# A change to a kernel

A Trainium2 kernel in raw Bass. Each change is traced through the code before it is run; then its result is given, and at the end why.

## The inputs

From the reference program:

~~~python
kernel_name = 'mk_conv_seq_d1_conv_nhwc192_e599f2'
_drawn_inputs = setup_inputs
def setup_inputs(seed: int = 0):
    np.random.seed(seed)
    _w = jnp.asarray
    def _rec_inputs():
        import jax
        import jax.numpy as jnp
        _gk = jax.random.key(seed)
        x = 7.572e-06 + 1 * jax.random.normal(jax.random.fold_in(_gk, 1), (16, 56, 56, 192), jnp.float32)
        return x
    x = _rec_inputs()
    def _L0_conv_setup():
        import jax, jax.numpy as jnp
        import numpy as np
        WS = 7
        SHIFT = 3
        NH = 6
        def layernorm(x, w, b, eps=1e-05):
            mu = jnp.mean(x, axis=-1, keepdims=True)
            var = jnp.var(x, axis=-1, keepdims=True)
            return (x - mu) * jax.lax.rsqrt(var + eps) * w + b
        key = jax.random.key(seed)
        ks = jax.random.split(key, 8)
        B, H, W, C = (16, 56, 56, 192)
        hid = 4 * C
        s = lambda k, shape, fan: jax.random.normal(k, shape, jnp.float32) * fan ** (-0.5)
        return {'x': jax.random.normal(ks[0], (B, H, W, C), jnp.float32), 'ln1_w': jnp.ones((C,), jnp.float32), 'ln1_b': jnp.zeros((C,), jnp.float32), 'qkv_w': s(ks[1], (C, 3 * C), C), 'qkv_b': jnp.zeros((3 * C,), jnp.float32), 'proj_w': s(ks[2], (C, C), C), 'proj_b': jnp.zeros((C,), jnp.float32), 'ln2_w': jnp.ones((C,), jnp.float32), 'ln2_b': jnp.zeros((C,), jnp.float32), 'mlp_w1': s(ks[3], (C, hid), C), 'mlp_b1': jnp.zeros((hid,), jnp.float32), 'mlp_w2': s(ks[4], (hid, C), hid), 'mlp_b2': jnp.zeros((C,), jnp.float32)}
    _L0_conv_all = _L0_conv_setup()
    _L0_conv_in = {k: v for k, v in _L0_conv_all.items() if k in ('ln1_w', 'ln1_b', 'qkv_w', 'qkv_b', 'proj_w', 'proj_b', 'ln2_w', 'ln2_b', 'mlp_w1', 'mlp_b1', 'mlp_w2', 'mlp_b2', )}
    del _L0_conv_all
    return {
        "x": x,
        "L0_conv_ln1_w": _L0_conv_in["ln1_w"],
        "L0_conv_ln1_b": _L0_conv_in["ln1_b"],
        "L0_conv_qkv_w": _L0_conv_in["qkv_w"],
        "L0_conv_qkv_b": _L0_conv_in["qkv_b"],
        "L0_conv_proj_w": _L0_conv_in["proj_w"],
        "L0_conv_proj_b": _L0_conv_in["proj_b"],
        "L0_conv_ln2_w": _L0_conv_in["ln2_w"],
        "L0_conv_ln2_b": _L0_conv_in["ln2_b"],
        "L0_conv_mlp_w1": _L0_conv_in["mlp_w1"],
        "L0_conv_mlp_b1": _L0_conv_in["mlp_b1"],
        "L0_conv_mlp_w2": _L0_conv_in["mlp_w2"],
        "L0_conv_mlp_b2": _L0_conv_in["mlp_b2"],
    }
def setup_inputs(seed=0):
    import zlib
    import numpy as np
    out = dict(_drawn_inputs(seed))
    spreads = {'L0_conv_ln1_w': (1.0, 0.2),
     'L0_conv_ln1_b': (0.0, 0.1),
     'L0_conv_qkv_b': (0.0, 0.1),
     'L0_conv_proj_b': (0.0, 0.1),
     'L0_conv_ln2_w': (1.0, 0.2),
     'L0_conv_ln2_b': (0.0, 0.1),
     'L0_conv_mlp_b1': (0.0, 0.1),
     'L0_conv_mlp_b2': (0.0, 0.1)}
    factors = {}
    for name, (base, spread) in spreads.items():
        noise = np.random.default_rng([zlib.crc32(name.encode()), seed]).standard_normal(out[name].shape)
        drawn = base * np.exp(spread * noise) if base else spread * noise
        out[name] = jnp.asarray(drawn.astype(out[name].dtype))
    for name, factor in factors.items():
        out[name] = (out[name] * factor).astype(out[name].dtype)
    return out
~~~

## The kernel

This version passes the check below. Parts that the changes do not touch are left out, as marked.

~~~python
from contextlib import ExitStack
import numpy as np
import concourse.bass as bass
from concourse import mybir
ALU = mybir.AluOpType
ACT = mybir.ActivationFunctionType
AX = mybir.AxisListType
F32 = mybir.dt.float32
F32R = mybir.dt.float32r
IMAGES, SIDE, C = 16, 56, 192
WS, SHIFT, HEADS = 7, 3, 6
HD = C // HEADS
TOK = WS * WS
ROWS_W = SIDE // WS
GROUPS = IMAGES * ROWS_W
WIN = ROWS_W
PAIRS = WIN // 2
EVEN = TOK + 1
N = WIN * EVEN
WIDE = 64
M = WIN * TOK
COLS = WIN * WIDE
HID = 4 * C
KC = HID // 128
# ... lines 25 to 30 stand in the diff
    with ExitStack() as ctx:
        def sb(name, shape, dt=F32):
            return ctx.enter_context(nc.sbuf_tensor(name, shape, dt))
        def sem(name):
            return ctx.enter_context(nc.semaphore(name))
        ident = sb("ident", [128, 128])
        raw = sb("raw", [128, 2, HID])
        wqkv = sb("wqkv", [128, 4, 3 * C], F32R)
        wproj = sb("wproj", [128, 4, C], F32R)
        w1 = sb("w1", [128, 4, HID], F32R)
        w2 = sb("w2", [128, KC, 4, 128], F32R)
        lnw = sb("lnw", [128, 2, 2])
        lnb = sb("lnb", [128, 2, 2])
        bias = sb("bias", [128, 5 + KC])
        biasf = sb("biasf", [128, 5 + KC])
        projb = sb("projb", [128, C])
        b2 = sb("b2", [128, 2])
        twice = sb("twice", [128, B])
        mhalf = sb("mhalf", [128, PAIRS])
        eps = sb("eps", [128, PAIRS])
        xin = sb("xin", [128, 2, PAIRS, C])
        xb = sb("xb", [128, PAIRS, C])
        st1 = sb("st1", [128, PAIRS, 6])
        mv1 = sb("mv1", [128, PAIRS, 2])
        ve1 = sb("ve1", [128, PAIRS])
        rs1 = sb("rs1", [128, PAIRS])
        z1 = sb("z1", [128, PAIRS, C])
        zh1 = sb("zh1", [128, 2, COLS], F32R)
        zl1 = sb("zl1", [128, COLS], F32R)
        qA = sb("qA", [128, N + WIDE - EVEN])
        qB = sb("qB", [64, N + WIDE - EVEN])
        kA = sb("kA", [128, WIN, 4, TOK])
        kB = sb("kB", [64, WIN, 2, TOK])
        vd = sb("vd", [128, PAIRS, 3, 2, 2, HD])
        prob = sb("prob", [128, PAIRS, HEADS, 64])
        mx = sb("mx", [128, PAIRS, HEADS])
        psum_row = sb("psum_row", [128, PAIRS, HEADS])
        rcp = sb("rcp", [128, PAIRS, HEADS])
        pt = sb("pt", [128, PAIRS, 3, 2, TOK])
        oh = sb("oh", [128, 2, COLS], F32R)
        ol = sb("ol", [128, COLS], F32R)
# ... lines 72 to 77 left out
        zh2 = sb("zh2", [128, 2, M], F32R)
        zl2 = sb("zl2", [128, M], F32R)
        g = sb("g", [128, KC, M])
        gh = sb("gh", [128, KC, M], F32R)
        gl = sb("gl", [128, KC, M], F32R)
# ... lines 83 to 85 left out
        ps = ctx.enter_context(nc.psum_tensor("ps", [128, 8, 512], F32))
        QK = (0, 1, 6)
        V = 3
        S = (5, 2, 0, 1)
        T2 = 6
        H = (5, 2, 7, 6, 3, 4)
        Y = (5, 2)
        TY = (5, 2)
        T1 = 3
        TP = (0, 1, 7, 6)
        PV = (0, 1)
        PROJ = (3, 7)
        consts_loaded = sem("consts_loaded")
        raw_loaded = sem("raw_loaded")
        ident_ready = sem("ident_ready")
        twice_ready = sem("twice_ready")
        raw_scaled = sem("raw_scaled")
        w_hi = sem("w_hi")
        w_lo = sem("w_lo")
        bias_mm = sem("bias_mm")
        bias_ready = sem("bias_ready")
        zeroed = sem("zeroed")
        pads_ready = sem("pads_ready")
        x_loaded = [sem("x_loaded0"), sem("x_loaded1")]
        stored = [sem("stored0"), sem("stored1")]
        bn1, mv1_done, ve1_done, rs1_done, z1_done = map(sem, ("bn1", "mv1_done", "ve1_done", "rs1_done", "z1_done"))
        bn2, mv2_done, ve2_done, rs2_done, z2_done = map(sem, ("bn2", "mv2_done", "ve2_done", "rs2_done", "z2_done"))
        xb_done = sem("xb_done")
        t1_done, zh1_done, zl1_done = map(sem, ("t1_done", "zh1_done", "zl1_done"))
        t2_done, zh2_done, zl2_done = map(sem, ("t2_done", "zh2_done", "zl2_done"))
        qk_done = sem("qk_done")
        v_done = sem("v_done")
        qk_ready = sem("qk_ready")
        v_ready = sem("v_ready")
        s_done = sem("s_done")
        smax = sem("smax")
        s_sub = sem("s_sub")
# ... lines 123 to 129 stand in the diff
        spare_done = sem("spare_done")
        oh_ready = sem("oh_ready")
        ol_ready = sem("ol_ready")
        proj_done = sem("proj_done")
        x2_done = sem("x2_done")
# ... lines 135 to 141 stand in the diff
        yo_done = sem("yo_done")
        def wait(eng, s, per_group, group, k):
            v = group * per_group + k
            if not isinstance(v, int) or v > 0:
                eng.wait_ge(s, v)
        def pair_of(buf, pair):
# ... lines 148 to 153 stand in the diff
            for w in range(WIN):
                at = 64 * (w % 2)
                for c0, nc_ in (((WS * w + SHIFT, WS),) if w < WIN - 1 else ((WS * w + SHIFT, WS - SHIFT), (0, SHIFT))):
                    for r0, nr in ((top, WS - SHIFT), (low, SHIFT)):
                        yield at, nr * nc_, w // 2, (r0 + c0) * C, [[SIDE * C, nr], [C, nc_], [1, C]]
                        at += nr * nc_
        def iterations(eng, body, last=GROUPS - 4):
            for i in range(3):
                body(i, i % 2)
            with eng.Fori(0, (last - 2) // 2) as j:
                body(j * 2 + 3, 1)
                body(j * 2 + 4, 0)
            for i in range(last + 1, GROUPS + 1):
                body(i, i % 2)
        def attends(i):
            return not isinstance(i, int) or i < GROUPS
        def feeds(i):
# ... lines 171 to 176 stand in the diff
        block = ctx.enter_context(nc.Block())
        @block.sync
        def _(sp):
            nload = 0
            def const(dst, src):
                nonlocal nload
                sp.dma_start(dst, src).then_inc(consts_loaded, 16)
                nload += 1
            def column(v, lo, n):
                return bass.AP(v.tensor, v.offset + lo, [[1, n], [1, 1]])
            def row(v):
                return bass.AP(v.tensor, v.offset, [[0, 128], [1, C]])
            def load_x(g_row, win_row, parity):
                for p0, np_, pair, off, ap in moves(g_row, win_row):
                    sp.dma_start(xin[p0:p0 + np_, parity, pair, :], bass.AP(x.tensor, off, ap))\
                      .then_inc(x_loaded[parity], 16)
            def load_raw(w, segments):
                at = 0
                for lo, hi in segments:
                    cols = slice(at, at + hi - lo)
                    at += hi - lo
                    sp.dma_start(raw[:, 0, cols], w[0:A, lo:hi]).then_inc(raw_loaded, 16)
                    sp.dma_start(raw[0:B, 1, cols], w[A:C, lo:hi]).then_inc(raw_loaded, 16)
                    sp.dma_start(raw[B:128, 1, cols], w[A:C, lo:hi]).then_inc(raw_loaded, 16)
            sp.wait_ge(zeroed, 2)
            for n, (w, b) in enumerate(((ln1_w, ln1_b), (ln2_w, ln2_b))):
                for src, dst in ((w, lnw), (b, lnb)):
                    const(dst[:, n, 0:1], column(src, 0, A))
                    const(dst[0:B, n, 1:2], column(src, A, B))
                    const(dst[B:128, n, 1:2], column(src, A, B))
            for t, lo, p0, n in ((0, 0, 0, 128), (1, C, 0, 128), (2, A, 0, 64), (2, C + A, 64, 64),
                                 (3, 2 * C, 0, 128), (4, 2 * C + A, 0, 64)):
                const(bias[p0:p0 + n, t:t + 1], column(qkv_b, lo, n))
            for k in range(KC):
                const(bias[:, 5 + k:6 + k], column(mlp_b1, 128 * k, 128))
# ... lines 212 to 225 left out
            sp.dma_start(raw[:, :, :].rearrange("p a n -> p (a n)")[:, 0:KC * C]
                         .rearrange("p (k n) -> p k n", n=C),
                         mlp_w2.rearrange("(k p) n -> p k n", p=128)).then_inc(raw_loaded, 16)
            def body(i, parity):
# ... lines 230 to 234 left out
                if feeds(i):
                    prev = i - 1
                    wait(sp, yo_done, 2, prev, 2)
                    for p0, np_, pair, off, ap in moves(prev // ROWS_W, prev % ROWS_W):
                        sp.dma_start(bass.AP(out.tensor, off, ap), yo[p0:p0 + np_, 1 - parity, pair, :])\
# ... lines 240 to 244 left out
        def _(pool):
# ... lines 246 to 249 left out
            for n in range(2):
                pool.wait_ge(twice_ready, n + 1)
                pool.affine_select(out=twice[:, :], in_=twice[:, :], compare_op=ALU.not_equal, fill=1.0, base=-B * n,
                                   pattern=[[-1, B]], channel_multiplier=1).then_inc(twice_ready, 1)
            pool.wait_ge(ident_ready, 1)
            pool.affine_select(out=ident[:, :], in_=ident[:, :], compare_op=ALU.not_equal, fill=1.0, base=0,
                               pattern=[[-1, 128]], channel_multiplier=1).then_inc(ident_ready, 1)
            pool.memset(mhalf[:, :], -0.5)
            pool.memset(eps[:, :], EPS)
            for t in (kA, kB, vd, prob, x2, z1, z2, yT):
                pool.memset(t[:], 0.0)
            for t in (zh1, oh, zl1, ol, w2, qA, qB):
                last = pool.memset(t[:] if t is qA or t is qB else t[:].bitcast(F32), 0.0)
            last.then_inc(pads_ready, 1)
            pool.wait_ge(pads_ready, 1)
            pool.wait_ge(consts_loaded, 16 * NCONST)
            def add_proj_bias(grp, parity):
                wait(pool, x_loaded[parity], 16 * MOVES, grp // 2, 16 * MOVES)
                wait(pool, x2_done, 2, grp - 1, 2)
                pool.tensor_tensor(xb[:, :, :], xin[:, parity, :, :],
                                   projb[:, :].unsqueeze(1).broadcast_to([128, PAIRS, C]), ALU.add)\
                    .then_inc(xb_done, 1)
            def rstd(mv, ve, rs, mv_done, ve_done, rs_done, grp, used):
                wait(pool, mv_done, 1, grp, 1)
                wait(pool, used, 1, grp - 1, 1)
                pool.tensor_tensor(ve[:, :], mv[:, :, 1], eps[:, :], ALU.add).then_inc(ve_done, 1)
                wait(pool, ve_done, 1, grp, 1)
                pool.tensor_tensor(rs[:, :], ve[:, :], mhalf[:, :], ALU.pow).then_inc(rs_done, 1)
            rstd(mv1, ve1, rs1, mv1_done, ve1_done, rs1_done, 0, z1_done)
            add_proj_bias(0, 0)
            rstd(mv1, ve1, rs1, mv1_done, ve1_done, rs1_done, 1, z1_done)
# ... lines 281 to 297 stand in the diff
                if more(i):
                    add_proj_bias(i + 1, 1 - parity)
            iterations(pool, body)
        @block.vector
        def _(dve):
            dve.wait_ge(pads_ready, 1)
            def norm_stats(src, st, mv, bn, mv_done, grp):
                for p in range(PAIRS):
                    last = dve.bn_stats(st[:, p, :], src[:, p, :])
                last.then_inc(bn, 1)
                wait(dve, bn, 1, grp, 1)
                dve.nop(nofuse=True)
                for p in range(PAIRS):
                    last = dve.bn_aggr(mv[:, p, :], st[:, p, :])
                last.then_inc(mv_done, 1)
            def norm_apply(src, mv, rs, z, grp, mv_done, rs_done, z_done):
                wait(dve, rs_done, 1, grp, 1)
                wait(dve, mv_done, 1, grp, 1)
                for p in range(PAIRS):
                    last = dve.tensor_scalar(z[:, p, :], src[:, p, :], mv[:, p, 0:1], rs[:, p:p + 1],
                                             ALU.subtract, ALU.mult)
# ... lines 319 to 327 stand in the diff
                wait(dve, x_loaded[parity], 16 * MOVES, grp // 2, 16 * MOVES)
                wait(dve, z1_done, 1, grp - 1, 1)
                norm_stats(xin[:, parity, :, :], st1, mv1, bn1, mv1_done, grp)
            def apply1(grp, parity):
                wait(dve, t1_done, 1, grp - 1, 1)
                norm_apply(xin[:, parity, :, :], mv1, rs1, z1, grp, mv1_done, rs1_done, z1_done)
            dve.wait_ge(consts_loaded, 16 * NCONST)
            stats1(0, 0)
            apply1(0, 0)
            for stage, (w, cols, n) in enumerate(((wqkv, 3 * C, 0), (w1, HID, 1), (wproj, C, None))):
                dve.wait_ge(raw_loaded, 16 * sum(RAWS[:stage + 1]))
                if n is not None:
                    dve.wait_ge(bias_mm, stage + 1)
                    for part in range(2):
                        last = dve.tensor_scalar(raw[:, part, 0:cols], raw[:, part, 0:cols], lnw[:, n, part:part + 1],
                                                 None, ALU.mult)
                    last.then_inc(raw_scaled, 1)
                    dve.wait_ge(raw_scaled, stage + 1)
                for part in range(2):
                    last = dve.tensor_copy(w[:, 2 * part, :], raw[:, part, 0:cols])
                last.then_inc(w_hi, 1)
                dve.wait_ge(w_hi, stage + 1)
                for part in range(2):
                    last = dve.tensor_tensor(w[:, 2 * part + 1, :], raw[:, part, 0:cols],
                                             w[:, 2 * part, :].bitcast(F32), ALU.subtract)
                last.then_inc(w_lo, 1)
                if n == 0:
                    dve.tensor_tensor(biasf[:, 0:4], ps[:, 0, 0:4], bias[:, 0:4], ALU.add)
                    dve.tensor_tensor(biasf[0:64, 4:5], ps[0:64, 0, 4:5], bias[0:64, 4:5], ALU.add)\
                       .then_inc(bias_ready, 1)
                if n == 1:
                    dve.tensor_tensor(biasf[:, 5:5 + KC], ps[:, 1, 0:KC], bias[:, 5:5 + KC], ALU.add)\
                       .then_inc(bias_ready, 1)
            dve.wait_ge(raw_loaded, 16 * sum(RAWS))
            raw2 = raw[:, :, :].rearrange("p a n -> p (a n)")[:, 0:KC * C].rearrange("p (k n) -> p k n", n=C)
# ... lines 363 to 366 left out
            dve.tensor_tensor(w2[:, :, 1, :], raw2[:, :, 0:A], w2[:, :, 0, :].bitcast(F32), ALU.subtract)
            dve.tensor_tensor(w2[:, :, 2, B:128], raw2[:, :, A:C], w2[:, :, 2, 0:B].bitcast(F32), ALU.subtract)\
               .then_inc(w_lo, 1)
            dve.wait_ge(bias_ready, 2)
            low_parts(T1, zh1, zl1, zh1_done, zl1_done, 0)
            stats1(1, 1)
            def scores(i, pairs):
                wait(dve, pt_done, PAIRS, i - 1, PAIRS)
                for p in pairs:
                    s = ps[:, S[p], 0:HEADS * TOK].rearrange("p (h k) -> p h k", k=TOK)
                    wait(dve, s_done, PAIRS, i, p + 1)
                    dve.tensor_reduce(mx[:, p, :], s, AX.X, ALU.max).then_inc(smax, 1)
                    wait(dve, smax, PAIRS, i, p + 1)
                    dve.tensor_tensor(prob[:, p, :, 0:TOK], s,
                                      mx[:, p, :].unsqueeze(2).broadcast_to([128, HEADS, TOK]), ALU.subtract)\
                       .then_inc(s_sub, 1)
            def hidden(prev, m):
                wait(dve, g_done, KC, prev, m + 1)
                wait(dve, y_done, 2, prev - 1, 2)
                dve.tensor_copy(gh[:, m, :], g[:, m, :]).then_inc(gh_ready, 1)
            def residual(half, bank, src, dst, add_done):
                dve.tensor_tensor(dst[:, 2 * half:2 * half + 2, :],
                                  ps[:, bank, :].rearrange("p (q n) -> p q n", n=256)[:, :, 0:C],
                                  src[:, 2 * half:2 * half + 2, :], ALU.add).then_inc(add_done, 1)
            def result(prev, parity, half):
                if half == 0:
                    wait(dve, stored[parity], 16 * MOVES, prev // 2, 0)
                wait(dve, ty_done, 2, prev, half + 1)
                residual(half, TY[half], x2, yo[:, parity, :, :], yo_done)
            def row_sums(i, half):
                wait(dve, p_exp, 2, i, half + 1)
                pairs = slice(2 * half, 2 * half + 2)
                dve.tensor_reduce(psum_row[:, pairs, :], prob[:, pairs, :, 0:TOK], AX.X, ALU.add).then_inc(p_sum, 1)
                wait(dve, p_sum, 2, i, half + 1)
                dve.reciprocal(rcp[:, pairs, :], psum_row[:, pairs, :]).then_inc(p_rcp, 1)
            def body(i, parity):
                prev = i - 1
                if attends(i):
                    scores(i, (0, 1))
                if feeds(i):
                    low_parts(T2, zh2, zl2, zh2_done, zl2_done, prev)
                if attends(i):
                    scores(i, (2, 3))
                if more(i):
                    apply1(i + 1, 1 - parity)
# ... lines 412 to 431 stand in the diff
                if attends(i):
                    wait(dve, xb_done, 1, i, 1)
                    wait(dve, yo_done, 2, i - 1, 2)
                    wait(dve, z2_done, 1, i - 1, 1)
                    for half in range(2):
                        wait(dve, proj_done, 2, i, half + 1)
                        residual(half, PROJ[half], xb, x2, x2_done)
                    wait(dve, x2_done, 2, i, 2)
                    norm_stats(x2, st2, mv2, bn2, mv2_done, i)
                    if more(i + 1):
                        stats1(i + 2, parity)
                    wait(dve, t2_done, 1, i - 1, 1)
                    norm_apply(x2, mv2, rs2, z2, i, mv2_done, rs2_done, z2_done)
            iterations(dve, body)
        @block.scalar
        def _(act):
            act.wait_ge(pads_ready, 1)
            act.wait_ge(bias_ready, 2)
            act.wait_ge(ident_ready, 2)
# ... lines 451 to 459 stand in the diff
                for h in range(4):
                    r = slice(32 * h, 32 * h + 32)
# ... lines 462 to 468 stand in the diff
                    act.activation(kB[r, :, h, :], windows(ps[s, QK[2], 0:N], TOK, EVEN), ACT.Identity,
                                   bias=biasf[s, 2:3])
                act.activation(qB[:, 0:N], ps[0:64, QK[2], 0:N], ACT.Identity, bias=biasf[0:64, 2:3])\
# ... lines 472 to 478 stand in the diff
                        src = vps[64 * w:64 * w + 64, :, 0:C].rearrange("p q (j e d) -> p q j e d", j=3, e=2)
                        last = act.activation(vd[64 * par:64 * par + 64, :, :, w, par, :], src[:, :, :, par, :],
                                              ACT.Copy)
                last.then_inc(v_ready, 1)
            high_parts(T1, zh1, t1_done, zh1_done, 0)
            queries_and_keys(0)
            def body(i, parity):
                prev = i - 1
# ... lines 487 to 499 stand in the diff
                    for half in range(2):
                        pairs = slice(2 * half, 2 * half + 2)
# ... lines 502 to 517 stand in the diff
                        wait(act, ty_done, 2, prev - 1, 2)
# ... lines 519 to 530 stand in the diff
        @block.tensor
        def _(pe):
            pe.wait_ge(pads_ready, 1)
            pe.wait_ge(ident_ready, 2)
            pe.wait_ge(twice_ready, 3)
            pe.wait_ge(consts_loaded, 16 * NCONST)
            def transposes(bank, z, t_done):
                for p in range(PAIRS):
                    for part in range(2):
                        last = pe.transpose(ps[:, bank + part, 128 * p:128 * p + 128],
                                            z[:, p, 64 * part:64 * part + 128], ident[:, :])
                last.then_inc(t_done, 1)
            def offsets(bank, n, tiles):
                for col, (c0, m) in enumerate(tiles):
                    pe.matmul(ps[0:m, bank, col:col + 1], raw[:, 0, c0:c0 + m], lnb[:, n, 0:1], start=True, stop=False)
                    last = pe.matmul(ps[0:m, bank, col:col + 1], raw[0:64, 1, c0:c0 + m], lnb[0:64, n, 1:2],
                                     start=False, stop=True)
                last.then_inc(bias_mm, 1)
            pe.wait_ge(raw_loaded, 16 * RAWS[0])
            offsets(0, 0, [(128 * t, 128) for t in range(4)] + [(512, 64)])
            wait(pe, z1_done, 1, 0, 1)
            transposes(T1, z1, t1_done)
            pe.wait_ge(raw_loaded, 16 * (RAWS[0] + RAWS[1]))
# ... lines 554 to 564 stand in the diff
                    else:
# ... lines 566 to 574 stand in the diff
            def v(i):
                wait(pe, x2_done, 2, i - 1, 1)
                for p in range(PAIRS):
                    last = project(ps[:, V + p // 2, 256 * (p % 2):256 * (p % 2) + C], zh1, zl1, wqkv,
# ... lines 579 to 606 stand in the diff
                    for k in range(KC):
                        wait(pe, gh_ready, KC, prev, k + 1)
                        for half in halves:
                            pe.matmul(ps[:, Y[part], 0:M], w2[:, k, half, :], gh[:, k, :],
# ... lines 611 to 617 stand in the diff
            def turn_result(prev):
                wait(pe, yT_ready, 2, prev, 2)
                for p in range(PAIRS):
                    bank, c0 = TY[p // 2], 256 * (p % 2)
                    pe.transpose(ps[:, bank, c0:c0 + A], pair_of(yT[:, 0, :], p), ident[:, :])
                    last = pe.matmul(ps[:, bank, c0 + A:c0 + C], pair_of(yT[:, 1, :], p), twice[:, :], start=True,
                                     stop=True)
                    if p % 2:
# ... lines 626 to 632 stand in the diff
                        last = pe.transpose(ps[:, TP[p], 128 * j:128 * j + 128],
                                            prob[:, p, 2 * j:2 * j + 2, :].rearrange("p h k -> p (h k)"), ident[:, :])
                    last.then_inc(pt_done, 1)
# ... lines 636 to 657 stand in the diff
            def body(i, parity):
                prev = i - 1
                if attends(i):
                    v(i)
                    s(i, (0, 1))
                if feeds(i):
# ... lines 664 to 670 stand in the diff
                if feeds(i):
                    mlp1(prev)
                    mlp2_high(prev)
                    mlp2_low(prev, 0)
                if more(i):
                    wait(pe, z1_done, 1, i + 1, 1)
                    if feeds(i):
                        wait(pe, g_done, KC, prev, KC)
                    else:
                        wait(pe, v_ready, 1, i, 1)
                    transposes(T1, z1, t1_done)
                if attends(i):
                    turn_probs(i)
                if feeds(i):
                    mlp2_low(prev, 1)
                if attends(i):
                    pv(i)
                if feeds(i):
                    turn_result(prev)
                if attends(i):
                    proj(i)
                if more(i):
                    qk(i + 1)
            iterations(pe, body)
_INS = ["x"] + ["L0_conv_" + n for n in ("ln1_w", "ln1_b", "qkv_w", "qkv_b", "proj_w", "proj_b", "ln2_w", "ln2_b",
                                         "mlp_w1", "mlp_b1", "mlp_w2", "mlp_b2")]
def kernel(**inputs):
    import concourse.bacc as bacc
    from concourse.bass_utils import run_bass_kernel_spmd
    nc = bacc.Bacc("TRN2", target_bir_lowering=False, num_devices=1)
    arrays, args = {}, []
    for name in _INS:
# ... lines 703 to 709 left out
~~~

## The check

Each version is built for the chip and then run in the instruction-level simulator with its race detector on. The run must end, and the outputs must be finite and agree with the reference within bounds. A version can fail by a data race, a semaphore race, a deadlock, NaN or inf, wrong values, a read of memory that it has not written, or a refusal by the build. The simulator fills memory that was never written with NaN and refuses most reads of bytes that still belong to an earlier tile.

## Change 1, to the kernel above

~~~diff
--- before.py
+++ after.py
@@ -25,6 +25,7 @@
 A, B = 128, C - 128
 SCALE = float(HD) ** -0.5
 EPS = 1e-5
+GL_POOL = 4
 MOVES = 2 * (WIN + 1)
 def swin_kernel(nc, x, ln1_w, ln1_b, qkv_w, qkv_b, proj_w, proj_b, ln2_w, ln2_b, mlp_w1, mlp_b1, mlp_w2,
                 mlp_b2, out):
@@ -123,7 +124,7 @@
         p_exp = sem("p_exp")
         p_sum = sem("p_sum")
         p_rcp = sem("p_rcp")
-        p_norm = sem("p_norm")
+        p_norm = [sem("p_norm_pool"), sem("p_norm_dve")]
         pt_done = sem("pt_done")
         pt_ready = sem("pt_ready")
         pv_done = sem("pv_done")
@@ -135,7 +136,7 @@
         h_done = sem("h_done")
         g_done = sem("g_done")
         gh_ready = sem("gh_ready")
-        gl_ready = sem("gl_ready")
+        gl_ready = [sem("gl_ready_pool"), sem("gl_ready_dve")]
         y_done = sem("y_done")
         yT_ready = sem("yT_ready")
         ty_done = sem("ty_done")
@@ -148,6 +149,10 @@
             return buf[:, 2 * WIDE * pair:2 * WIDE * (pair + 1)]
         def windows(cols, n=EVEN, stride=WIDE):
             return cols.rearrange("p (w t) -> p w t", t=stride)[:, :, 0:n]
+        def of_half(cols, half):
+            return windows(cols, TOK)[:, WIN // 2 * half:WIN // 2 * (half + 1), :]
+        def outputs(half, part):
+            return windows(ps[:, PV[half], part * N // 2:(part + 1) * N // 2], TOK, EVEN)
         def moves(image_rows, win_row):
             top = (image_rows * SIDE + win_row * WS + SHIFT) * SIDE
             low = (image_rows * SIDE + ((win_row + 1) % ROWS_W) * WS) * SIDE
@@ -171,6 +176,22 @@
             return not isinstance(i, int) or i > 0
         def more(i):
             return not isinstance(i, int) or i < GROUPS - 1
+        def normalise(eng, i, half):
+            wait(eng, p_rcp, 2, i, half + 1)
+            for p in (2 * half, 2 * half + 1):
+                eng.tensor_tensor(prob[:, p, :, 0:TOK], prob[:, p, :, 0:TOK],
+                                  rcp[:, p, :].unsqueeze(2).broadcast_to([128, HEADS, TOK]), ALU.mult)\
+                   .then_inc(p_norm[half], 1)
+        def hidden_low(eng, prev, m):
+            wait(eng, gh_ready, KC, prev, m + 1)
+            wait(eng, y_done, 2, prev - 1, 2)
+            own, n = (1, KC - GL_POOL) if m >= GL_POOL else (0, GL_POOL)
+            eng.tensor_tensor(gl[:, m, :], g[:, m, :], gh[:, m, :].bitcast(F32), ALU.subtract).then_inc(gl_ready[own], 1)
+        def wait_hidden_low(eng, prev, m):
+            if m < GL_POOL:
+                wait(eng, gl_ready[0], GL_POOL, prev, m + 1)
+            else:
+                wait(eng, gl_ready[1], KC - GL_POOL, prev, m + 1 - GL_POOL)
         QKV_ORDER = ((0, 128), (C, C + 128), (A, C), (C + A, 2 * C), (2 * C, 3 * C))
         RAWS = (3 * len(QKV_ORDER), 3, 3, 1)
         NCONST = 12 + 6 + KC + 3
@@ -281,17 +302,10 @@
             def body(i, parity):
                 prev = i - 1
                 if feeds(i):
-                    for m in range(KC):
-                        wait(pool, gh_ready, KC, prev, m + 1)
-                        wait(pool, y_done, 2, prev - 1, 2)
-                        pool.tensor_tensor(gl[:, m, :], g[:, m, :], gh[:, m, :].bitcast(F32), ALU.subtract)\
-                            .then_inc(gl_ready, 1)
-                if attends(i):
-                    for p in range(PAIRS):
-                        wait(pool, p_rcp, 2, i, p // 2 + 1)
-                        pool.tensor_tensor(prob[:, p, :, 0:TOK], prob[:, p, :, 0:TOK],
-                                           rcp[:, p, :].unsqueeze(2).broadcast_to([128, HEADS, TOK]), ALU.mult)\
-                            .then_inc(p_norm, 1)
+                    for m in range(GL_POOL):
+                        hidden_low(pool, prev, m)
+                if attends(i):
+                    normalise(pool, i, 0)
                     rstd(mv2, ve2, rs2, mv2_done, ve2_done, rs2_done, i, z2_done)
                     if more(i + 1):
                         rstd(mv1, ve1, rs1, mv1_done, ve1_done, rs1_done, i + 2, z1_done)
@@ -319,9 +333,10 @@
                 last.then_inc(z_done, 1)
             def low_parts(bank, zh, zl, hi_done, lo_done, grp):
                 stride, n = (WIDE, EVEN) if zh is zh1 else (TOK, TOK)
-                wait(dve, hi_done, 1, grp, 1)
+                wait(dve, hi_done, 2, grp, 1)
                 dve.tensor_tensor(windows(zl[:, :], n, stride), windows(ps[:, bank, :], n),
-                                  windows(zh[:, 0, :], n, stride).bitcast(F32), ALU.subtract)
+                                  windows(zh[:, 0, :], n, stride).bitcast(F32), ALU.subtract).then_inc(lo_done, 1)
+                wait(dve, hi_done, 2, grp, 2)
                 dve.tensor_tensor(windows(zh[0:64, 1, :], n, stride), windows(ps[64:128, bank + 1, :], n),
                                   windows(zh[64:128, 1, :], n, stride).bitcast(F32), ALU.subtract).then_inc(lo_done, 1)
             def stats1(grp, parity):
@@ -412,20 +427,24 @@
                 if feeds(i):
                     for m in range(KC):
                         hidden(prev, m)
+                        if m >= GL_POOL:
+                            hidden_low(dve, prev, m)
                 if attends(i):
                     row_sums(i, 0)
                     row_sums(i, 1)
+                    normalise(dve, i, 1)
                 if more(i):
                     low_parts(T1, zh1, zl1, zh1_done, zl1_done, i + 1)
                 if attends(i):
-                    wait(dve, oh_ready, 2, i, 1)
-                    dve.scalar_tensor_tensor(windows(ol[:, :], TOK), windows(ps[:, PV[0], 0:N], TOK, EVEN),
-                                             biasf[:, 3:4], windows(oh[:, 0, :], TOK).bitcast(F32),
-                                             ALU.add, ALU.subtract).then_inc(ol_ready, 1)
-                    wait(dve, oh_ready, 2, i, 2)
-                    dve.scalar_tensor_tensor(windows(oh[64:128, 1, :], TOK), windows(ps[0:64, PV[1], 0:N], TOK, EVEN),
-                                             biasf[0:64, 4:5], windows(oh[0:64, 1, :], TOK).bitcast(F32),
-                                             ALU.add, ALU.subtract).then_inc(ol_ready, 1)
+                    for half in range(2):
+                        wait(dve, oh_ready, 4, i, 2 * half + 1)
+                        dve.scalar_tensor_tensor(of_half(ol[:, :], half), outputs(half, 0), biasf[:, 3:4],
+                                                 of_half(oh[:, 0, :], half).bitcast(F32), ALU.add, ALU.subtract)\
+                           .then_inc(ol_ready, 1)
+                        wait(dve, oh_ready, 4, i, 2 * half + 2)
+                        dve.scalar_tensor_tensor(of_half(oh[64:128, 1, :], half), outputs(half, 1)[0:64],
+                                                 biasf[0:64, 4:5], of_half(oh[0:64, 1, :], half).bitcast(F32),
+                                                 ALU.add, ALU.subtract).then_inc(ol_ready, 1)
                 if feeds(i):
                     result(prev, 1 - parity, 0)
                     result(prev, 1 - parity, 1)
@@ -451,9 +470,10 @@
             def high_parts(bank, zh, t_done, hi_done, grp):
                 stride, n = (WIDE, EVEN) if zh is zh1 else (TOK, TOK)
                 wait(act, t_done, 1, grp, 1)
-                act.activation(zh[:, :, :].rearrange("p a (w t) -> p a w t", t=stride)[:, :, :, 0:n],
-                               ps[:, bank:bank + 2, :].rearrange("p a (w t) -> p a w t", t=WIDE)[:, :, :, 0:n],
-                               ACT.Copy).then_inc(hi_done, 1)
+                act.activation(windows(zh[:, 0, :], n, stride), windows(ps[:, bank, :], n), ACT.Copy)\
+                   .then_inc(hi_done, 1)
+                act.activation(windows(zh[64:128, 1, :], n, stride), windows(ps[64:128, bank + 1, :], n), ACT.Copy)\
+                   .then_inc(hi_done, 1)
             def queries_and_keys(grp):
                 wait(act, s_done, PAIRS, grp - 1, PAIRS)
                 wait(act, qk_done, 3, grp, 1)
@@ -462,7 +482,7 @@
                     act.activation(kA[r, :, h, :], windows(ps[r, QK[1], 0:N], TOK, EVEN), ACT.Identity,
                                    bias=biasf[r, 1:2])
                 wait(act, qk_done, 3, grp, 2)
-                act.activation(qA[:, 0:N], ps[:, QK[0], 0:N], ACT.Identity, bias=biasf[:, 0:1])
+                act.activation(qA[:, 0:N], ps[:, QK[0], 0:N], ACT.Identity, bias=biasf[:, 0:1]).then_inc(qk_ready, 1)
                 wait(act, qk_done, 3, grp, 3)
                 for h in range(2):
                     r, s = slice(32 * h, 32 * h + 32), slice(64 + 32 * h, 96 + 32 * h)
@@ -472,7 +492,7 @@
                    .then_inc(qk_ready, 1)
             def values(i):
                 wait(act, v_done, 1, i, 1)
-                wait(act, pv_done, 1, i - 1, 1)
+                wait(act, pv_done, 2, i - 1, 2)
                 vps = ps[:, V:V + 2, :].rearrange("p b (q n) -> p (b q) n", n=256)
                 for w in range(2):
                     for par in range(2):
@@ -487,13 +507,13 @@
                 if attends(i):
                     values(i)
                 if feeds(i):
+                    wait(act, h_done, KC, prev - 1, KC)
+                    high_parts(T2, zh2, t2_done, zh2_done, prev)
                     wait(act, spare_done, 1, prev - 1, 1)
                     act.activation(spare[:, :], ident[0:1, 0:1], ACT.Gelu).then_inc(spare_done, 1)
-                    wait(act, h_done, KC, prev - 1, KC)
-                    high_parts(T2, zh2, t2_done, zh2_done, prev)
                     for m in range(KC):
                         wait(act, h_done, KC, prev, m + 1)
-                        wait(act, gl_ready, KC, prev - 1, m + 1)
+                        wait_hidden_low(act, prev - 1, m)
                         act.activation(g[:, m, :], ps[:, H[m], 0:M], ACT.Gelu, bias=biasf[:, 5 + m:6 + m])\
                            .then_inc(g_done, 1)
                 if attends(i):
@@ -502,16 +522,16 @@
                         wait(act, s_sub, PAIRS, i, 2 * half + 2)
                         act.activation(prob[:, pairs, :, 0:TOK], prob[:, pairs, :, 0:TOK], ACT.Exp, scale=SCALE)\
                            .then_inc(p_exp, 1)
-                if more(i):
-                    wait(act, v_done, 1, i, 1)
-                    high_parts(T1, zh1, t1_done, zh1_done, i + 1)
-                if attends(i):
-                    wait(act, pv_done, 1, i - 1, 1)
+                if attends(i):
+                    wait(act, pv_done, 2, i - 1, 2)
                     for p in range(PAIRS):
                         wait(act, pt_done, PAIRS, i, p + 1)
                         act.activation(pt[:, p, :, :, :],
                                        ps[:, TP[p], 0:384].rearrange("p (j w q) -> p j w q", j=3, w=2)[:, :, :, 0:TOK],
                                        ACT.Copy).then_inc(pt_ready, 1)
+                if more(i):
+                    wait(act, v_done, 1, i, 1)
+                    high_parts(T1, zh1, t1_done, zh1_done, i + 1)
                 if feeds(i):
                     for part in range(2):
                         wait(act, y_done, 2, prev, part + 1)
@@ -519,12 +539,13 @@
                         act.activation(windows(yT[:, part, :], TOK), windows(ps[:, Y[part], 0:M], TOK, TOK),
                                        ACT.Identity, bias=b2[:, part:part + 1]).then_inc(yT_ready, 1)
                 if attends(i):
-                    wait(act, pv_done, 1, i, 1)
                     wait(act, proj_done, 2, i - 1, 2)
-                    act.activation(windows(oh[:, 0, :], TOK), windows(ps[:, PV[0], 0:N], TOK, EVEN), ACT.Identity,
-                                   bias=biasf[:, 3:4]).then_inc(oh_ready, 1)
-                    act.activation(windows(oh[0:64, 1, :], TOK), windows(ps[0:64, PV[1], 0:N], TOK, EVEN), ACT.Identity,
-                                   bias=biasf[0:64, 4:5]).then_inc(oh_ready, 1)
+                    for half in range(2):
+                        wait(act, pv_done, 2, i, half + 1)
+                        act.activation(of_half(oh[:, 0, :], half), outputs(half, 0), ACT.Identity, bias=biasf[:, 3:4])\
+                           .then_inc(oh_ready, 1)
+                        act.activation(of_half(oh[0:64, 1, :], half), outputs(half, 1)[0:64], ACT.Identity,
+                                       bias=biasf[0:64, 4:5]).then_inc(oh_ready, 1)
                 if more(i):
                     queries_and_keys(i + 1)
             iterations(act, body)
@@ -554,11 +575,12 @@
             offsets(1, 1, [(128 * k, 128) for k in range(KC)])
             pe.wait_ge(w_lo, 4)
             pe.wait_ge(bias_ready, 2)
-            def project(dst, zh, zl, w, cols, pair=None, waits={}):
-                for n, (act_, part) in enumerate(((zh[:, 0, :], 0), (zh[:, 0, :], 1), (zl[:, :], 0),
-                                                  (zh[:, 1, :], 2), (zh[:, 1, :], 3))):
-                    for s, group, k in waits.get(n, ()):
-                        wait(pe, s, 2, group, k)
+            def project(dst, zh, zl, w, cols, pair=None, passes=range(5), waits={}):
+                operands = ((zh[:, 0, :], 0), (zh[:, 0, :], 1), (zl[:, :], 0), (zh[:, 1, :], 2), (zh[:, 1, :], 3))
+                for n in passes:
+                    act_, part = operands[n]
+                    for s, per_group, group, k in waits.get(n, ()):
+                        wait(pe, s, per_group, group, k)
                     if pair is None:
                         last = pe.matmul(dst, cols(w, part), act_ if zh is zh2 else windows(act_), start=(n == 0),
                                          stop=(n == 4))
@@ -566,9 +588,9 @@
                         last = pe.matmul(dst, pair_of(act_, pair), cols(w, part), start=(n == 0), stop=(n == 4))
                 return last
             def qk(i):
-                wait(pe, zh1_done, 1, i, 1)
-                wait(pe, zl1_done, 1, i, 1)
-                wait(pe, ol_ready, 2, i - 1, 2)
+                wait(pe, zh1_done, 2, i, 2)
+                wait(pe, zl1_done, 2, i, 2)
+                wait(pe, ol_ready, 4, i - 1, 4)
                 for t in (1, 0, 2):
                     project(ps[:, QK[t], 0:N], zh1, zl1, wqkv, lambda w, part: w[:, part, 128 * t:128 * t + 128])\
                         .then_inc(qk_done, 1)
@@ -579,28 +601,34 @@
                                    lambda w, part: w[:, part, 2 * C:3 * C], pair=p)
                 last.then_inc(v_done, 1)
             def s(i, pairs):
-                if 0 in pairs:
-                    wait(pe, qk_ready, 1, i, 1)
-                for p in pairs:
-                    if p < 2:
-                        wait(pe, yo_done, 2, i - 2, p + 1)
-                    for w in range(2):
-                        c0, r = (2 * p + w) * EVEN, slice(64 * w, 64 * w + 64)
-                        pe.matmul(ps[r, S[p], 0:4 * TOK], qA[:, c0:c0 + WIDE],
-                                  kA[:, 2 * p + w, :, :].rearrange("p h k -> p (h k)"), start=True, stop=True)
-                        last = pe.matmul(ps[r, S[p], 4 * TOK:6 * TOK], qB[:, c0:c0 + WIDE],
-                                         kB[:, 2 * p + w, :, :].rearrange("p h k -> p (h k)"), start=True, stop=True)
-                    last.then_inc(s_done, 1)
+                for lo, n, q, k in ((0, 4, qA, kA), (4, 2, qB, kB)):
+                    wait(pe, qk_ready, 2, i, 1 if lo == 0 else 2)
+                    for p in pairs:
+                        if lo == 0 and p < 2:
+                            wait(pe, yo_done, 2, i - 2, p + 1)
+                        for w in range(2):
+                            c0, r = (2 * p + w) * EVEN, slice(64 * w, 64 * w + 64)
+                            last = pe.matmul(ps[r, S[p], lo * TOK:(lo + n) * TOK], q[:, c0:c0 + WIDE],
+                                             k[:, 2 * p + w, :, :].rearrange("p h k -> p (h k)"), start=True, stop=True)
+                        if lo:
+                            last.then_inc(s_done, 1)
             def mlp1(prev):
-                wait(pe, zh2_done, 1, prev, 1)
-                wait(pe, zl2_done, 1, prev, 1)
-                for m in range(KC):
-                    if m < 2 and attends(prev + 1):
+                def chunk(m, passes, waits={}):
+                    return project(ps[:, H[m], 0:M], zh2, zl2, w1, lambda w, part: w[:, part, 128 * m:128 * m + 128],
+                                   passes=passes, waits=waits)
+                wait(pe, zh2_done, 2, prev, 1)
+                for m in range(2):
+                    if attends(prev + 1):
                         wait(pe, s_sub, PAIRS, prev + 1, m + 1)
+                    chunk(m, (0, 1))
+                for m in range(2):
+                    chunk(m, (2,), {2: [(zl2_done, 2, prev, 1)]})
+                for m in range(2):
+                    chunk(m, (3, 4), {3: [(zh2_done, 2, prev, 2), (zl2_done, 2, prev, 2)]}).then_inc(h_done, 1)
+                for m in range(2, KC):
                     if m == 4 and attends(prev + 1):
                         wait(pe, v_ready, 1, prev + 1, 1)
-                    project(ps[:, H[m], 0:M], zh2, zl2, w1, lambda w, part: w[:, part, 128 * m:128 * m + 128])\
-                        .then_inc(h_done, 1)
+                    chunk(m, range(5)).then_inc(h_done, 1)
             def mlp2_high(prev):
                 for part, halves in ((0, (0, 1)), (1, (2,))):
                     wait(pe, g_done, KC, prev, part + 1)
@@ -611,7 +639,7 @@
                                       start=(k == 0 and half == halves[0]), stop=False)
             def mlp2_low(prev, part):
                 for k in range(KC):
-                    wait(pe, gl_ready, KC, prev, k + 1)
+                    wait_hidden_low(pe, prev, k)
                     last = pe.matmul(ps[:, Y[part], 0:M], w2[:, k, 3 * part, :], gl[:, k, :], start=False,
                                      stop=(k == KC - 1))
                 last.then_inc(y_done, 1)
@@ -626,7 +654,7 @@
                         last.then_inc(ty_done, 1)
             def turn_probs(i):
                 for p in range(PAIRS):
-                    wait(pe, p_norm, PAIRS, i, p + 1)
+                    wait(pe, p_norm[p // 2], 2, i, p % 2 + 1)
                     if p >= 2:
                         wait(pe, g_done, KC, i - 1, p + 1)
                     for j in range(3):
@@ -636,22 +664,25 @@
             def pv(i):
                 wait(pe, v_ready, 1, i, 1)
                 for p in range(PAIRS):
-                    wait(pe, pt_ready, PAIRS, i, p + 1 if p else 2)
+                    wait(pe, pt_ready, PAIRS, i, p + 1)
                     for w in range(2):
-                        c0 = (2 * p + w) * EVEN
                         for j in range(3):
                             r = slice(64 * (j % 2), 64 * (j % 2) + 64)
-                            last = pe.matmul(ps[r, PV[j // 2], c0:c0 + TOK],
+                            c0 = (j // 2) * N // 2 + (2 * (p % 2) + w) * EVEN
+                            last = pe.matmul(ps[r, PV[p // 2], c0:c0 + TOK],
                                              vd[:, p, j, w, :, :].rearrange("p e d -> p (e d)"),
                                              pt[:, p, j, w, :], start=True, stop=True)
-                last.then_inc(pv_done, 1)
+                    if p % 2:
+                        last.then_inc(pv_done, 1)
             def proj(i):
                 if more(i):
-                    wait(pe, zl1_done, 1, i + 1, 1)
-                for p in range(PAIRS):
-                    parts = {0: [(oh_ready, i, 1)], 2: [(ol_ready, i, 1)], 3: [(oh_ready, i, 2), (ol_ready, i, 2)]}
+                    wait(pe, zl1_done, 2, i + 1, 2)
+                for p in range(PAIRS):
+                    a, b = 2 * (p // 2) + 1, 2 * (p // 2) + 2
+                    parts = {0: [(oh_ready, 4, i, a)], 2: [(ol_ready, 4, i, a)],
+                             3: [(oh_ready, 4, i, b), (ol_ready, 4, i, b)]}
                     last = project(ps[:, PROJ[p // 2], 256 * (p % 2):256 * (p % 2) + C], oh, ol, wproj,
-                                   lambda w, part: w[:, part, :], pair=p, waits=parts if p == 0 else {})
+                                   lambda w, part: w[:, part, :], pair=p, waits={} if p % 2 else parts)
                     if p % 2:
                         last.then_inc(proj_done, 1)
             qk(0)
@@ -664,7 +695,7 @@
                     wait(pe, z2_done, 1, prev, 1)
                     wait(pe, x2_done, 2, prev, 2)
                     if attends(i):
-                        wait(pe, qk_ready, 1, i, 1)
+                        wait(pe, qk_ready, 2, i, 2)
                     transposes(T2, z2, t2_done)
                 if attends(i):
                     s(i, (2, 3))
~~~

### Trace

1. The diff, hunk by hunk.
 - `GL_POOL = 4` is added. `p_norm` and `gl_ready` become two-element lists.
 - Helpers `of_half`, `outputs`, `normalise`, `hidden_low` and `wait_hidden_low` are added.
 - Pool keeps gl chunks 0..3 and prob pairs 0,1. DVE takes chunks 4,5 and pairs 2,3.
 - `low_parts` and `high_parts` split per half, so zh*_done and zl*_done count 2 per group.
 - DVE `ol` and ACT `oh` run per half. `oh_ready` and `ol_ready` count 4, `pv_done` counts 2.
 - `qk_ready` counts 2.
 - ACT: `spare` moves after `high_parts(T2)`, and the pt copies move before `high_parts(T1)`.
 - PE: `project` takes passes, `s` is reordered, `mlp1` interleaves chunks 0 and 1, `pv` uses bank PV[p // 2], and `proj` waits per half.

2. gl counts. Pool increments `gl_ready[0]` 4 times a group and DVE `gl_ready[1]` twice. PE's `wait_hidden_low(pe, prev, k)` for prev=0 waits 1,2,3,4 on the first and 1,2 on the second. For prev=54 these are 217..220 and 109,110. ACT's `wait_hidden_low(act, prev - 1, m)` at prev=0 gives values of zero or less, hence no wait. Can g be overwritten early? The gl subtraction follows the gh copy through `gh_ready`, so one wait covers both readers. gl itself is reused only after `y_done` of prev-1. Each semaphore has one incrementing engine, so different increments cannot meet one wait.

3. prob. DVE runs `row_sums(i, 1)` and then `normalise(dve, i, 1)`, which waits `p_rcp` 2i+2, so rcp has landed. PE waits `p_norm[p // 2], 2, i, p % 2 + 1`: for i=0 that is 1,2 on each list entry. The next overwrite of prob is in `scores`, behind `pt_done` of all four pairs. The rcp that Pool reads is rewritten only after new scores, which wait on the same `pt_done`. Ordered.

4. Splitting. ACT writes zh[:,0] and increments to 2g+1, then writes zh[64:128,1] and increments to 2g+2. DVE's first subtraction reads `bank` at 2g+1 while ACT may read `bank + 1`: separate banks. The second waits 2g+2 and fills zh[0:64,1], which ACT no longer writes. Does any reader see that half unwritten? `qk` waits `zl1_done, 2, i, 2`, which follows the DVE write. `mlp1` pass 3 waits `zl2_done, 2, prev, 2`. Padding columns of zh1 come from Pool's memset of zh1. zh2 has stride 49 and 392 columns, all written. The zh1 overwrite stays behind `v_done`, and zh2 behind `h_done`.

5. `mlp1`. Chunks 0 and 1 use banks 5 and 2, so interleaved passes do not clear each other's has_written bits. Only pass 0 starts. Chunks 2 and 3 use banks 7 and 6, which hold T2. Could they overwrite it before it is read? Chunk 0's pass 3 has already waited for `zl2_done` 2prev+2, after both T2 banks were read. h_done still rises in chunk order 0,1,2..5.

6. `s`. The first increment of `qk_ready` is on qA, after the kA activations on the strict-FIFO ACT queue. The second is on qB, after kB. `s(0,(0,1))` waits 1 and then 2. Banks 5 and 2 wait on `yo_done` as needed. Pairs 2 and 3 take banks 0 and 1, whose QK data ACT had read by then. The qB group starts in other columns of the bank, so its bit clear does not alter finished data. T2 into bank 6 waits `qk_ready, 2, i, 2`, hence after the QK[2] reads.

7. `pv`. N=400, so part 1 starts at column 200, and the last column is 200+150+48=398, under 512. p=0 writes bank 0 after `pt_ready` 4i+1. Bank 0 is TP[0], already copied. Does it still touch bank 1, which the old wait of 2 protected? No: pairs 0 and 1 go to bank 0 only, and pair 2 reaches bank 1 after `pt_ready` 4i+3. j=0 and j=1 fill partitions 0:128 of part 0, and j=2 fills 0:64 of part 1. Readers take `outputs(half, 1)[0:64]`, so unwritten partitions are not read. Shapes are [128,4,49] and [64,4,49] on both sides. PSUM to SBUF on ACT and DVE is legal, and each DVE operation has a single PSUM tensor input.

8. `oh` and `ol`. ACT reads bank PV[0] part 0 and increments `oh_ready` to 4i+1, then reads PV[0] part 1. DVE waits only 4i+1 before reading PV[0] part 0. Are two engines on one bank at once? Yes. Nothing orders DVE's first read against ACT's second, both cover partitions 0:64, and half 1 repeats this in bank 1. Before the change the parts lay in different banks. The Trainium skill's PSUM page says two engines on one bank and quadrant collide on silicon, reads against reads included. Both accesses here are reads of disjoint columns, so no byte has an unordered write and computed values cannot depend on their order. Whether the simulator's detector reports a read-read bank overlap is not shown by the printed code. This remains open as a real hazard.

9. PE against these readers. Half 0 reads bank 0 after `pv_done` 2i+1 while PE writes bank 1. `qk(i+1)` overwrites both banks only after `ol_ready` 4i+4, itself after all four `oh_ready` counts. `proj` for p=0 waits oh 1, ol 1, then oh 2 and ol 2. For p=2 it waits 3 and 4. Pair columns 128p..128p+127 are windows 2p and 2p+1, matching `of_half`. oh reuse waits for `proj_done` of i-1.

10. Deadlock. ACT now waits `pt_done` before `high_parts(T1)`. PE reaches `turn_probs` after the T1 transposes, needing `g_done`, `z1_done` and p_norm. DVE gives `p_norm[1]` before `low_parts(T1)`, and its `row_sums` needs only `p_exp`, issued earlier on ACT. Pool's normalise needs `gh_ready` and `p_rcp`, both issued earlier on DVE. PE's `pv` needs `pt_ready`, and `proj` needs `zl1_done`, each reachable by then. At i=0 feeds is false and the MLP parts drop out. At i=56 attends is false, and `mlp1` skips its `s_sub` and `v_ready` waits. No cycle.

11. `spare` after `high_parts` writes only its own cell, behind its `spare_done` wait. `pair_of` and the zero padding of oh and ol are unaffected.

12. Weighing. Every byte dependence closes, and counts agree in the first, middle and last trips. The riskiest access is DVE's read of `outputs(half, 0)` beside ACT's read of `outputs(half, 1)` in the same bank. It is harmless to values, since the next writer waits `ol_ready, 4, i - 1, 4`, but it would be a bank conflict if the detector counts two reads. The forecast leans to a pass, with a bank conflict as the main alternative.

Verdict before the run: it passes the check (chance of passing: 60 in 100).

### Result

The version failed with a data race.

~~~text
PsumBankConflict: PSUM bank conflict (core 0): DVE READ(ps) and the earlier Activation READ(ps) both use PSUM bank 0, partitions 0-31, and nothing orders them: the earlier instruction is Activation instruction #24 and engine DVE is only synchronized with Activation instructions through #23.
Prior Instruction I-2414 : ACT Activation out=[dt.float32r@oh_set+512:[[1024, 64], [64, 4], [1, 49]]] in=[dt.float32@ps_set+200:[[4096, 64], [50, 4], [1, 49]], dt.float32@biasf_set+4:[[11, 64], [1, 1]], 1, 0] func=ActivationFunctionType.Identity  update:S[oh_ready]++1
Current Instruction I-1394 : DVE TensorScalarPtr wait:S[oh_ready]>=1 out=[dt.float32r@ol_set:[[512, 128], [64, 4], [1, 49]]] in=[dt.float32@ps_set:[[4096, 128], [50, 4], [1, 49]], dt.float32@biasf_set+3:[[11, 128], [1, 1]], dt.float32@oh_set:[[1024, 128], [64, 4], [1, 49]]] op0=AluOpType.add reverse0=False op1=AluOpType.subtract reverse1=False apply_transpose=False is_tensor_scalar_addr=False is_scalar_tensor_tensor=True is_tensor_tensor_scan=False negate_second_output=False  update:S[ol_ready]++1
~~~

## Trying a fix

Step 8 found this. The printed ACT read at ps_set+200 is `outputs(0, 1)`; the DVE read at ps_set is `outputs(0, 0)`, released by `oh_ready` 1. DVE's first read must wait for both ACT reads of that half, hence `2 * half + 2`; half 1 in bank 1 shares this line.

~~~diff
--- before.py
+++ after.py
@@ -438,5 +438,5 @@
                 if attends(i):
                     for half in range(2):
-                        wait(dve, oh_ready, 4, i, 2 * half + 1)
+                        wait(dve, oh_ready, 4, i, 2 * half + 2)
                         dve.scalar_tensor_tensor(of_half(ol[:, :], half), outputs(half, 0), biasf[:, 3:4],
                                                  of_half(oh[:, 0, :], half).bitcast(F32), ALU.add, ALU.subtract)\
~~~

DVE enters bank PV[half] only after both ACT reads of it, for either half, while ACT may go on to the other bank. The four increments a group are unchanged, and ACT's two reads need nothing from DVE's subtraction, so no cycle arises. The later wait on the same count is redundant. The T1 and T2 splits use separate banks. A second fault hidden behind this early stop, or at a left-out line, is the remaining risk. Chance of passing: 88 in 100.

The patched version passed the check.

The run confirms that the patch cures the fault in the simulator; no chip run was made. It gives up only the overlap of DVE's part 0 read with ACT's part 1 read of the same half. The forecast's "DVE enters bank PV[half] only after both ACT reads of it" holds for these reads alone: `scores` also reads banks 0 and 1, earlier in the group. The passing run reported no other fault.

## Why change 1 failed

Two engines on one PSUM bank and quadrant collide, reads against reads and disjoint columns included; the rule is on the PSUM page of the Trainium skill. Before the change the two parts stood in `PV[0]` and `PV[1]`, so DVE's early wait was safe. If the reads overlap in time on a chip, that page's measurements give error 1004 and mostly wrong data in colliding readers.

The trace in hindsight. Step 8 found the exact pair and asked the right question, then discounted it: "computed values cannot depend on their order". That is false on the chip by the very page the step cites, which reports that colliding readers mostly get wrong data. The step also left open whether the detector counts two reads; the run shows that it does. Since `wait(dve, oh_ready, 4, i, 2 * half + 1)` can be met before ACT's second increment, the hazard could be forecast from the printed code and that page.

Step 12 repeats the slip by calling the access "harmless to values". The `ol_ready` wait that it cites orders PE's later writes, not the two reads. The patched version orders the reads themselves. Step 10 also has a wrong number, which played no part in the failure: `GROUPS` is 16 * 8 = 128, so `attends` is false at i=128, not at i=56.

To carry over. When a change packs two results into one PSUM bank, check that any two accesses by different engines to the same bank and quadrant are ordered, in either order, even if both only read and their columns are disjoint.
